# A change to a kernel

A Trainium2 kernel in Tile for eight cores. Each change is traced through the code before it is run; then its result is given, and at the end why.

## The inputs

From the reference program:

~~~python
kernel_name = 'mk_flamingo_gated_d1_seqx_r8_c07e05'
~~~

The reference program's inputs, by name, type and shape, before any split over the cores:

~~~text
x: bfloat16 [16, 56, 128]
ctx_1024: bfloat16 [16, 1500, 128]
g_xattn: bfloat16 [1]
g_ffn: bfloat16 [1]
L0_xattn_Wq: bfloat16 [128, 128]
L0_xattn_bq: bfloat16 [128]
L0_xattn_Wk: bfloat16 [128, 128]
L0_xattn_bk: bfloat16 [128]
L0_xattn_Wv: bfloat16 [128, 128]
L0_xattn_bv: bfloat16 [128]
L0_xattn_Wo: bfloat16 [128, 128]
L0_xattn_bo: bfloat16 [128]
L0_ffn_W1: bfloat16 [8, 128, 512]
L0_ffn_b1: bfloat16 [8, 512]
L0_ffn_W2: bfloat16 [8, 512, 128]
L0_ffn_b2: bfloat16 [8, 128]
L0_ffn_Wr: bfloat16 [128, 8]
L0_ffn_br: bfloat16 [8]
~~~

## The kernel

This version passes the check below.

~~~python
import ml_dtypes
import numpy as np
import concourse.tile as tile
from concourse import mybir
from concourse.libnrt import PhysicalAddress, get_dma_mask_from_physical, logical_to_physical_core_id
BF = mybir.dt.bfloat16
F32 = mybir.dt.float32
AF = mybir.ActivationFunctionType
ALU = mybir.AluOpType
AX = mybir.AxisListType
L, D, H, DK, E, HID = 56, 128, 16, 8, 8, 512
NB = 2
T = NB * L
EPS = 1e-5
def input_shard_spec():
    return {
        "x": (("core_a", "core_b", "hbm"), None, None),
        "ctx_1024": (("core_a", "core_b", "hbm"), None, None),
    }
def _spectral_rows():
    freq = np.concatenate([np.arange(29), np.arange(1, 28)])
    is_sin = np.arange(56) >= 29
    weight = np.where((freq == 0) | (freq == 28), 1.0, 2.0)
    return freq, is_sin, weight
def _tables():
    freq, is_sin, weight = _spectral_rows()
    n = np.arange(L)
    ang = 2 * np.pi * np.outer(n, freq) / L
    cos, sin = np.cos(ang), np.sin(ang)
    f1 = np.where(is_sin, -sin, cos)
    f2 = np.where(is_sin, cos, sin)
    fwd = np.zeros((128, 2, 128))
    icorr = np.zeros((128, NB, 2, L))
    sfwd = np.zeros((128, 2, 2, 128))
    iout = np.zeros((128, 2, T))
    edc = np.zeros((128, 128))
    for b in range(NB):
        r = slice(64 * b, 64 * b + 56)
        t = slice(L * b, L * b + L)
        fwd[t, 0, r], fwd[t, 1, r] = f1, f2
        icorr[r, b, 0] = (weight * cos).T / (L * DK)
        icorr[r, b, 1] = -(weight * sin).T / (L * DK)
        iout[r, 0, t] = (weight * cos).T / L
        iout[r, 1, t] = -(weight * sin).T / L
        edc[0, 64 * b] = L
        for j in range(2):
            m = min(32, L - 32 * j)
            sfwd[32 * b : 32 * b + m, j, 0, r] = f1[32 * j : 32 * j + m]
            sfwd[32 * b : 32 * b + m, j, 1, r] = f2[32 * j : 32 * j + m]
    eye = np.eye(128)
    cen = eye - 1.0 / 128
    ones = np.zeros((128, T))
    ones[0] = 1.0
    early = fwd.reshape(128, -1)
    late = np.concatenate(
        [
            icorr.reshape(128, -1),
            sfwd.reshape(128, -1),
            iout.reshape(128, -1),
            cen,
            eye,
            edc,
            ones,
        ],
        axis=1,
    )
    return early.astype(ml_dtypes.bfloat16), late.astype(ml_dtypes.bfloat16)
def kernel(tc: tile.TileContext, ins: dict, outs: list) -> None:
    nc = tc.nc
    out = outs[0]
    early_np, late_np = _tables()
    early_d = nc.inline_tensor(early_np, name="dft_early")
    late_d = nc.inline_tensor(late_np, name="dft_late")
    with (
        tc.sbuf_pool(name="w", bufs=1) as wp,
        tc.sbuf_pool(name="work", bufs=1) as sp,
        tc.psum_pool(name="ps", bufs=1) as pp,
    ):
        x = wp.tile([T, D], BF, name="x")
        ctx = wp.tile([T, D], BF, name="ctx")
        fwd = wp.tile([128, 2, 128], BF, name="fwd")
        late = wp.tile([128, late_np.shape[1]], BF, name="late")
        wq = wp.tile([128, D], BF, name="wq")
        wk = wp.tile([128, D], BF, name="wk")
        wv = wp.tile([128, D], BF, name="wv")
        wob = wp.tile([128, 2, D], BF, name="wob")
        wr = wp.tile([128, E], BF, name="wr")
        rows = wp.tile([128, 3, D], BF, name="rows")
        brow = wp.tile([128, E], BF, name="brow")
        b2row = wp.tile([128, E, D], BF, name="b2row")
        b1 = wp.tile([128, HID], BF, name="b1")
        gts = wp.tile([128, 2], BF, name="gts")
        w1 = wp.tile([128, E, HID], BF, name="w1")
        w2 = wp.tile([128, E, 4, D], BF, name="w2")
        negh = wp.tile([T, 1], F32, name="negh")
        nc.sync.dma_start(out=x[:], in_=ins["x"][:].rearrange("b l d -> (b l) d"))
        for b in range(NB):
            nc.scalar.dma_start(out=ctx[L * b : L * b + L, :], in_=ins["ctx_1024"][b, 0:L, :])
        nc.sync.dma_start(out=fwd[:], in_=early_d[:].rearrange("p (s r) -> p s r", s=2))
        nc.sync.dma_start(out=wk[:], in_=ins["L0_xattn_Wk"][:, :])
        nc.scalar.dma_start(out=wq[:], in_=ins["L0_xattn_Wq"][:, :])
        nc.sync.dma_start(out=late[:], in_=late_d[:, :])
        nc.sync.dma_start(out=wv[:], in_=ins["L0_xattn_Wv"][:, :])
        nc.sync.dma_start(out=wob[:, 0, :], in_=ins["L0_xattn_Wo"][:, :])
        w1v = ins["L0_ffn_W1"][:].rearrange("e d h -> d e h")
        w2v = ins["L0_ffn_W2"][:].rearrange("e (p c) d -> p e c d", c=4)
        for e0 in range(0, E, 4):
            nc.sync.dma_start(out=w1[:, e0 : e0 + 4, :], in_=w1v[:, e0 : e0 + 4, :])
            nc.sync.dma_start(out=w2[:, e0 : e0 + 4], in_=w2v[:, e0 : e0 + 4])
        land = nc.dram_tensor("land", [8, T, D], BF)
        blank = wp.tile([128, 7 * D], BF, name="blank")
        nc.vector.memset(blank[:], 0.0)
        nc.sync.dma_start(out=land[:].rearrange("r (q j) d -> (r q) (j d)", j=7), in_=blank[:])
        nc.gpsimd.memset(negh[:], -0.5)
        nc.gpsimd.memset(rows[:], 0.0)
        nc.gpsimd.memset(wob[:, 1, :], 0.0)
        nc.gpsimd.memset(b1[:], 0.0)
        nc.gpsimd.memset(brow[:], 0.0)
        nc.gpsimd.memset(b2row[:], 0.0)
        for i, n in enumerate(("L0_xattn_bq", "L0_xattn_bk", "L0_xattn_bv")):
            nc.gpsimd.dma_start(out=rows[0:1, i, :], in_=ins[n][:].unsqueeze(0))
        nc.gpsimd.dma_start(out=wob[0:1, 1, :], in_=ins["L0_xattn_bo"][:].unsqueeze(0))
        nc.gpsimd.dma_start(out=b1[0:E, :], in_=ins["L0_ffn_b1"][:, :])
        nc.gpsimd.dma_start(out=gts[:, 0:1], in_=ins["g_xattn"][:].unsqueeze(0).to_broadcast([128, 1]))
        nc.gpsimd.dma_start(out=gts[:, 1:2], in_=ins["g_ffn"][:].unsqueeze(0).to_broadcast([128, 1]))
        nc.gpsimd.dma_start(out=wr[:], in_=ins["L0_ffn_Wr"][:, :])
        nc.gpsimd.dma_start(out=brow[0:1, :], in_=ins["L0_ffn_br"][:].unsqueeze(0))
        nc.gpsimd.dma_start(out=b2row[0:1], in_=ins["L0_ffn_b2"][:].unsqueeze(0))
        o = 0
        def cut(width):
            nonlocal o
            o += width
            return late[:, o - width : o]
        icorr = cut(NB * 2 * L).rearrange("p (b c t) -> p b c t", b=NB, c=2)
        sfwd = cut(512).rearrange("p (j s r) -> p j s r", j=2, s=2)
        iout = cut(2 * T).rearrange("p (c t) -> p c t", c=2)
        cen_eye = late[:, o : o + 256]
        cut(128)
        eye = cut(128)
        edc = cut(128)
        ones = cut(T)
        def bank(tag, shape, dtype=F32, bufs=1):
            return pp.tile(shape, dtype, name=tag, tag=tag, bufs=bufs)
        st = sp.tile([T, 6], F32, name="st")
        mv = sp.tile([T, 2], F32, name="mv")
        ve = sp.tile([T, 1], F32, name="ve")
        rstd = sp.tile([T, 1], F32, name="rstd")
        xn = sp.tile([T, D], BF, name="xn")
        nc.vector.bn_stats(out=st[:], in_=x[:])
        nc.vector.bn_aggr(out=mv[:], in_=st[:])
        nc.vector.tensor_scalar(out=ve[:], in0=mv[:, 1:2], scalar1=EPS, scalar2=None, op0=ALU.add)
        nc.gpsimd.tensor_tensor(out=rstd[:], in0=ve[:], in1=negh[:], op=ALU.pow)
        nc.vector.tensor_scalar(
            out=xn[:], in0=x[:], scalar1=mv[:, 0:1], scalar2=rstd[:], op0=ALU.subtract, op1=ALU.mult
        )
        tg = sp.tile([128, 2], F32, name="tg")
        nc.scalar.activation(tg[:], gts[:], AF.Tanh)
        zk_p = bank("h", [128, 256], bufs=4)
        nc.tensor.matmul(zk_p[:], ctx[:], fwd[0:T].rearrange("p s r -> p (s r)"), start=True, stop=True)
        zk = sp.tile([128, 2, 128], BF, name="zk")
        nc.scalar.copy(zk[:].rearrange("p s r -> p (s r)"), zk_p[:])
        kv_p = bank("h", [128, 3, 128], bufs=4)
        for s in range(2):
            nc.tensor.matmul(kv_p[:, s, :], zk[:, s, :], wk[:], start=s == 0, stop=False)
            if s == 0:
                nc.tensor.matmul(kv_p[:, s, :], edc, rows[:, 1, :], start=False, stop=False)
        nc.tensor.matmul(kv_p[:, 2, :], zk[:, 0, :], wv[:], start=False, stop=False)
        nc.tensor.matmul(kv_p[:, 2, :], edc, rows[:, 2, :], start=False, stop=True)
        kv = sp.tile([128, 3, 128], BF, name="kv")
        nc.scalar.copy(kv[:], kv_p[:])
        zq_p = bank("h", [128, 128], bufs=4)
        nc.tensor.matmul(zq_p[:], xn[:], fwd[0:T, 0, :], start=True, stop=True)
        zq = sp.tile([128, 128], BF, name="zq")
        nc.scalar.copy(zq[:], zq_p[:])
        q_p = bank("h", [128, 128], bufs=4)
        nc.tensor.matmul(q_p[:], zq[:], wq[:], start=True, stop=False)
        nc.tensor.matmul(q_p[:], edc, rows[:, 0, :], start=False, stop=True)
        prod = sp.tile([128, 2, H, DK], F32, name="prod")
        nc.vector.tensor_tensor(
            out=prod[:].rearrange("p c h d -> p c (h d)"),
            in0=q_p[:].unsqueeze(1).to_broadcast([128, 2, 128]),
            in1=kv[:, 0:2, :],
            op=ALU.mult,
        )
        ps = sp.tile([128, 2, 32], BF, name="ps")
        nc.gpsimd.memset(ps[:], 0.0)
        with nc.allow_low_precision(reason="bf16 spectrum"):
            nc.vector.tensor_reduce(out=ps[:, :, 0:H], in_=prod[:], op=ALU.add, axis=AX.X)
        corr = bank("s", [64, L], bufs=2)
        for b in range(NB):
            for c in range(2):
                nc.tensor.matmul(
                    corr[32 * b : 32 * b + 32, :], ps[:, c, :], icorr[:, b, c, :], start=c == 0, stop=c == 1
                )
        nmax = sp.tile([64, 1], F32, name="nmax")
        top = sp.tile([64, 8], F32, name="top")
        ex = sp.tile([64, L], F32, name="ex")
        sm = sp.tile([64, L], F32, name="sm")
        ssum = sp.tile([64, 1], F32, name="ssum")
        srec = sp.tile([64, 1], F32, name="srec")
        sn = sp.tile([64, 64], BF, name="sn")
        st_ = sp.tile([128, 2, 32], BF, name="st_")
        nc.gpsimd.memset(sn[:], 0.0)
        nc.gpsimd.memset(st_[:], 0.0)
        nc.vector.tensor_reduce(out=nmax[:], in_=corr[:], op=ALU.max, axis=AX.X, negate=True)
        nc.vector.max(out=top[:], in_=corr[:])
        nc.scalar.activation(ex[:], corr[:], AF.Exp, bias=nmax[:])
        nc.vector.scalar_tensor_tensor(
            out=sm[:], in0=corr[:], scalar=top[:, 3:4], in1=ex[:], op0=ALU.is_ge, op1=ALU.mult, accum_out=ssum[:]
        )
        nc.vector.reciprocal(srec[:], ssum[:])
        nc.vector.tensor_scalar(out=sn[:, 0:L], in0=sm[:], scalar1=srec[:], scalar2=None, op0=ALU.mult)
        nc.vector.transpose(out=st_[0:64].rearrange("p j h -> p (j h)"), in_=sn[:])
        s_p = bank("s", [128, 2, H], bufs=2)
        for s in range(2):
            for j in range(2):
                nc.tensor.matmul(s_p[:, s, :], sfwd[:, j, s, :], st_[:, j, 0:H], start=s + j == 0, stop=s + j == 2)
        pv = sp.tile([128, 2, H, DK], BF, name="pv")
        for c in range(2):
            nc.vector.tensor_tensor(
                out=pv[:, c],
                in0=s_p[:, c].unsqueeze(2).to_broadcast([128, H, DK]),
                in1=kv[:, 2, :].rearrange("p (h d) -> p h d", h=H),
                op=ALU.mult,
            )
        ot_p = bank("s", [128, T], bufs=2)
        for c in range(2):
            nc.tensor.matmul(
                ot_p[:], pv[:, c].rearrange("p h d -> p (h d)"), iout[:, c, :], start=c == 0, stop=c == 1
            )
        ot = sp.tile([128, T], BF, name="ot")
        nc.scalar.activation(ot[:], ot_p[:], AF.Copy, scale=tg[:, 0:1])
        xt_p = bank("h", [128, T], BF, bufs=4)
        nc.tensor.transpose(xt_p[:], x[:], eye[0:T, 0:T])
        xt = sp.tile([128, T], BF, name="xt")
        nc.scalar.copy(xt[:], xt_p[:])
        wom = sp.tile([128, 2], F32, name="wom")
        nc.vector.tensor_reduce(out=wom[:], in_=wob[:], op=ALU.add, axis=AX.X)
        wcat = sp.tile([128, 2, 2, D], BF, name="wcat")
        for i in range(2):
            nc.vector.scalar_tensor_tensor(
                out=wcat[:, i, 0, :],
                in0=wom[:, i : i + 1].to_broadcast([128, D]),
                scalar=-1.0 / D,
                in1=wob[:, i, :],
                op0=ALU.mult,
                op1=ALU.add,
            )
        nc.gpsimd.tensor_copy(wcat[:, :, 1, :], wob[:])
        tgrow = sp.tile([128, T], BF, name="tgrow")
        nc.gpsimd.tensor_scalar(out=tgrow[:], in0=ones, scalar1=tg[:, 0:1], scalar2=None, op0=ALU.mult)
        x1_p = bank("s", [T, 2, D], bufs=2)
        x1f = x1_p[:].rearrange("p s d -> p (s d)")
        nc.tensor.matmul(x1f, xt[:], cen_eye, start=True, stop=False)
        nc.tensor.matmul(x1f, tgrow[:], wcat[:, 1].rearrange("p s d -> p (s d)"), start=False, stop=False)
        nc.tensor.matmul(x1f, ot[:], wcat[:, 0].rearrange("p s d -> p (s d)"), start=False, stop=True)
        x1c = sp.tile([T, D], F32, name="x1c")
        sq = sp.tile([T, D], F32, name="sq")
        ssq = sp.tile([T, 1], F32, name="ssq")
        v2 = sp.tile([T, 1], F32, name="v2")
        r2 = sp.tile([T, 1], F32, name="r2")
        x2n = sp.tile([T, D], BF, name="x2n")
        nc.scalar.activation(sq[:], x1_p[:, 0, :], AF.Square, accum_out=ssq[:])
        nc.vector.tensor_scalar(out=v2[:], in0=ssq[:], scalar1=1.0 / D, scalar2=EPS, op0=ALU.mult, op1=ALU.add)
        nc.gpsimd.tensor_tensor(out=r2[:], in0=v2[:], in1=negh[:], op=ALU.pow)
        nc.vector.tensor_scalar(out=x2n[:], in0=x1_p[:, 0, :], scalar1=r2[:], scalar2=None, op0=ALU.mult)
        acc = sp.tile([T, D], F32, name="acc")
        nc.scalar.copy(acc[:], x1_p[:, 1, :])
        xt2_p = bank("s", [128, T], BF, bufs=2)
        nc.tensor.transpose(xt2_p[:], x2n[:], eye[0:T, 0:T])
        xt2 = sp.tile([128, T], BF, name="xt2")
        nc.vector.tensor_copy(xt2[:], xt2_p[:])
        h_ps = []
        for e in range(E):
            h_p = bank("h", [128, 4, T], bufs=4)
            for c in range(4):
                nc.tensor.matmul(
                    h_p[:, c, :],
                    b1[:].rearrange("p (q c) -> p c q", c=4)[:, c, :],
                    eye[:, e : e + 1].to_broadcast([128, T]),
                    start=c == 0,
                    stop=False,
                )
            h_ps.append(h_p)
        lg = bank("s", [T, E], bufs=2)
        hs = []
        for e in range(E):
            for c in range(4):
                nc.tensor.matmul(
                    h_ps[e][:, c, :],
                    w1[:, e, :].rearrange("p (q c) -> p c q", c=4)[:, c, :],
                    xt2[:],
                    start=False,
                    stop=c == 3,
                )
            if e == 0:
                nc.tensor.matmul(lg[:], xt2[:], wr[:], start=True, stop=False)
                nc.tensor.matmul(lg[:], ones, brow[:], start=False, stop=True)
            h_s = sp.tile([128, 4, T], BF, name="h_s", bufs=3)
            nc.scalar.activation(h_s[:], h_ps[e][:], AF.Gelu)
            hs.append(h_s)
            if e == 0:
                t2 = sp.tile([T, 8], F32, name="t2")
                nmid = sp.tile([T, 1], F32, name="nmid")
                th = sp.tile([T, E], F32, name="th")
                mk = sp.tile([T, E], F32, name="mk")
                u = sp.tile([T, E], F32, name="u")
                us = sp.tile([T, 1], F32, name="us")
                ur = sp.tile([T, 1], F32, name="ur")
                wt = sp.tile([T, E], F32, name="wt")
                nc.vector.max(out=t2[:], in_=lg[:])
                nc.vector.tensor_scalar(
                    out=nmid[:], in0=t2[:, 0:1], scalar1=t2[:, 1:2], scalar2=-0.5, op0=ALU.add, op1=ALU.mult
                )
                nc.scalar.activation(th[:], lg[:], AF.Tanh, bias=nmid[:])
                nc.vector.tensor_scalar(out=mk[:], in0=lg[:], scalar1=t2[:, 1:2], scalar2=None, op0=ALU.is_ge)
                nc.vector.scalar_tensor_tensor(
                    out=u[:], in0=th[:], scalar=1.0, in1=mk[:], op0=ALU.add, op1=ALU.mult, accum_out=us[:]
                )
                nc.vector.reciprocal(ur[:], us[:])
                nc.vector.tensor_scalar(
                    out=wt[:], in0=u[:], scalar1=ur[:], scalar2=tg[0:T, 1:2], op0=ALU.mult, op1=ALU.mult
                )
        mine = sp.tile([128, D], BF, name="mine")
        nc.gpsimd.memset(mine[:], 0.0)
        for e in range(E):
            o_p = bank("o", [T, D], bufs=2)
            dst = o_p[:]
            nc.tensor.matmul(dst, ones, b2row[:, e, :], start=True, stop=False)
            for c in range(4):
                nc.tensor.matmul(dst, hs[e][:, c, :], w2[:, e, c, :], start=False, stop=c == 3)
            nc.vector.scalar_tensor_tensor(
                out=mine[0:T, :] if e == E - 1 else acc[:],
                in0=dst,
                scalar=wt[:, e : e + 1],
                in1=acc[:],
                op0=ALU.mult,
                op1=ALU.add,
            )
        with tc.collective(replica_groups=[list(range(8))], shared_outs=[land[:]], sems=1) as cc:
            (recv,) = cc.sems
            for arm in tc.SwitchCoreId([mybir.EngineType.Pool]):
                rank = arm.logical % 8
                base = arm.logical - rank
                total = 0
                for r in range(8):
                    src = logical_to_physical_core_id(base + r, arm.node_id_4)
                    dst = logical_to_physical_core_id(base, arm.node_id_4)
                    mask = get_dma_mask_from_physical(src, dst)
                    total += bin(mask).count("1")
                    if r == rank:
                        pa = PhysicalAddress.from_phys(dst, node_id=arm.node_id_4)
                        cc.remote_dma(
                            land[rank],
                            mine[0:T, :],
                            remote_sem=recv,
                            dma_engine_mask=mask,
                            pid=pa.pnc,
                            routing_id=pa.rid,
                        )
                if rank == 0:
                    cc.wait_inc(recv, total, acquire=[land[:]])
        nc.sync.dma_start(out=out[:].rearrange("(r b) l d -> r (b l) d", r=8), in_=land[:])
~~~

## The check

Each version is built for the chip and then run in the instruction-level simulator with its race detector on. The run must end, and the outputs must be finite and agree with the reference within bounds. A version can fail by a data race, a semaphore race, a deadlock, NaN or inf, wrong values, a read of memory that it has not written, or a refusal by the build. The simulator fills memory that was never written with NaN and refuses most reads of bytes that still belong to an earlier tile. Tile gives a tile its slot at its first write; tiles of one tag take their slots in the order in which the code first writes them, while other ready work may be reordered; a deadlock over slots is found when the kernel is built. The race detector takes semaphore waits and drains, with what follows from them, as order. Queue order serves between TensorE's matmuls and transposes, except in the row-tile case below; on another engine it does not order a compute instruction's write after an earlier compute instruction's read, whatever the distance. It also counts as data races, when nothing orders them, two engines on one PSUM bank and 32-partition quadrant, reads included; two matmuls from different row tiles of one tiling mode into one bank and quadrant; and two Pool instructions in which different Q7 cores both read or both write the same 16 partitions, the cores being counted from each operand's start partition. A wait on an engine's compute instruction covers its earlier compute instructions. Most reads of SBUF or PSUM bytes last written under another tensor's name are refused, padding included.

## Change 1, to the kernel above

~~~diff
--- before.py
+++ after.py
@@ -32,38 +32,26 @@
     fwd = np.zeros((128, 2, 128))
     icorr = np.zeros((128, NB, 2, L))
     sfwd = np.zeros((128, 2, 2, 128))
-    iout = np.zeros((128, 2, T))
-    edc = np.zeros((128, 128))
+    iout = np.zeros((128, NB, 2, L))
     for b in range(NB):
         r = slice(64 * b, 64 * b + 56)
         t = slice(L * b, L * b + L)
         fwd[t, 0, r], fwd[t, 1, r] = f1, f2
         icorr[r, b, 0] = (weight * cos).T / (L * DK)
         icorr[r, b, 1] = -(weight * sin).T / (L * DK)
-        iout[r, 0, t] = (weight * cos).T / L
-        iout[r, 1, t] = -(weight * sin).T / L
-        edc[0, 64 * b] = L
+        iout[r, b, 0] = (weight * cos).T / L
+        iout[r, b, 1] = -(weight * sin).T / L
         for j in range(2):
             m = min(32, L - 32 * j)
             sfwd[32 * b : 32 * b + m, j, 0, r] = f1[32 * j : 32 * j + m]
             sfwd[32 * b : 32 * b + m, j, 1, r] = f2[32 * j : 32 * j + m]
     eye = np.eye(128)
-    cen = eye - 1.0 / 128
-    ones = np.zeros((128, T))
-    ones[0] = 1.0
-    early = fwd.reshape(128, -1)
-    late = np.concatenate(
-        [
-            icorr.reshape(128, -1),
-            sfwd.reshape(128, -1),
-            iout.reshape(128, -1),
-            cen,
-            eye,
-            edc,
-            ones,
-        ],
-        axis=1,
-    )
+    hexp = np.zeros((128, 128))
+    for b in range(NB):
+        for h in range(H):
+            hexp[32 * b + h, DK * h : DK * h + DK] = 1.0
+    early = np.concatenate([fwd.reshape(128, -1), eye, eye - 1.0 / 128], axis=1)
+    late = np.concatenate([a.reshape(128, -1) for a in (icorr, sfwd, iout, hexp)], axis=1)
     return early.astype(ml_dtypes.bfloat16), late.astype(ml_dtypes.bfloat16)
 def kernel(tc: tile.TileContext, ins: dict, outs: list) -> None:
     nc = tc.nc
@@ -71,272 +59,15 @@
     early_np, late_np = _tables()
     early_d = nc.inline_tensor(early_np, name="dft_early")
     late_d = nc.inline_tensor(late_np, name="dft_late")
+    land = nc.dram_tensor("land", [8, T, D], BF)
     with (
         tc.sbuf_pool(name="w", bufs=1) as wp,
         tc.sbuf_pool(name="work", bufs=1) as sp,
         tc.psum_pool(name="ps", bufs=1) as pp,
     ):
-        x = wp.tile([T, D], BF, name="x")
-        ctx = wp.tile([T, D], BF, name="ctx")
-        fwd = wp.tile([128, 2, 128], BF, name="fwd")
-        late = wp.tile([128, late_np.shape[1]], BF, name="late")
-        wq = wp.tile([128, D], BF, name="wq")
-        wk = wp.tile([128, D], BF, name="wk")
-        wv = wp.tile([128, D], BF, name="wv")
-        wob = wp.tile([128, 2, D], BF, name="wob")
-        wr = wp.tile([128, E], BF, name="wr")
-        rows = wp.tile([128, 3, D], BF, name="rows")
-        brow = wp.tile([128, E], BF, name="brow")
-        b2row = wp.tile([128, E, D], BF, name="b2row")
-        b1 = wp.tile([128, HID], BF, name="b1")
-        gts = wp.tile([128, 2], BF, name="gts")
-        w1 = wp.tile([128, E, HID], BF, name="w1")
-        w2 = wp.tile([128, E, 4, D], BF, name="w2")
-        negh = wp.tile([T, 1], F32, name="negh")
-        nc.sync.dma_start(out=x[:], in_=ins["x"][:].rearrange("b l d -> (b l) d"))
-        for b in range(NB):
-            nc.scalar.dma_start(out=ctx[L * b : L * b + L, :], in_=ins["ctx_1024"][b, 0:L, :])
-        nc.sync.dma_start(out=fwd[:], in_=early_d[:].rearrange("p (s r) -> p s r", s=2))
-        nc.sync.dma_start(out=wk[:], in_=ins["L0_xattn_Wk"][:, :])
-        nc.scalar.dma_start(out=wq[:], in_=ins["L0_xattn_Wq"][:, :])
-        nc.sync.dma_start(out=late[:], in_=late_d[:, :])
-        nc.sync.dma_start(out=wv[:], in_=ins["L0_xattn_Wv"][:, :])
-        nc.sync.dma_start(out=wob[:, 0, :], in_=ins["L0_xattn_Wo"][:, :])
-        w1v = ins["L0_ffn_W1"][:].rearrange("e d h -> d e h")
-        w2v = ins["L0_ffn_W2"][:].rearrange("e (p c) d -> p e c d", c=4)
-        for e0 in range(0, E, 4):
-            nc.sync.dma_start(out=w1[:, e0 : e0 + 4, :], in_=w1v[:, e0 : e0 + 4, :])
-            nc.sync.dma_start(out=w2[:, e0 : e0 + 4], in_=w2v[:, e0 : e0 + 4])
-        land = nc.dram_tensor("land", [8, T, D], BF)
-        blank = wp.tile([128, 7 * D], BF, name="blank")
-        nc.vector.memset(blank[:], 0.0)
-        nc.sync.dma_start(out=land[:].rearrange("r (q j) d -> (r q) (j d)", j=7), in_=blank[:])
-        nc.gpsimd.memset(negh[:], -0.5)
-        nc.gpsimd.memset(rows[:], 0.0)
-        nc.gpsimd.memset(wob[:, 1, :], 0.0)
-        nc.gpsimd.memset(b1[:], 0.0)
-        nc.gpsimd.memset(brow[:], 0.0)
-        nc.gpsimd.memset(b2row[:], 0.0)
-        for i, n in enumerate(("L0_xattn_bq", "L0_xattn_bk", "L0_xattn_bv")):
-            nc.gpsimd.dma_start(out=rows[0:1, i, :], in_=ins[n][:].unsqueeze(0))
-        nc.gpsimd.dma_start(out=wob[0:1, 1, :], in_=ins["L0_xattn_bo"][:].unsqueeze(0))
-        nc.gpsimd.dma_start(out=b1[0:E, :], in_=ins["L0_ffn_b1"][:, :])
-        nc.gpsimd.dma_start(out=gts[:, 0:1], in_=ins["g_xattn"][:].unsqueeze(0).to_broadcast([128, 1]))
-        nc.gpsimd.dma_start(out=gts[:, 1:2], in_=ins["g_ffn"][:].unsqueeze(0).to_broadcast([128, 1]))
-        nc.gpsimd.dma_start(out=wr[:], in_=ins["L0_ffn_Wr"][:, :])
-        nc.gpsimd.dma_start(out=brow[0:1, :], in_=ins["L0_ffn_br"][:].unsqueeze(0))
-        nc.gpsimd.dma_start(out=b2row[0:1], in_=ins["L0_ffn_b2"][:].unsqueeze(0))
-        o = 0
-        def cut(width):
-            nonlocal o
-            o += width
-            return late[:, o - width : o]
-        icorr = cut(NB * 2 * L).rearrange("p (b c t) -> p b c t", b=NB, c=2)
-        sfwd = cut(512).rearrange("p (j s r) -> p j s r", j=2, s=2)
-        iout = cut(2 * T).rearrange("p (c t) -> p c t", c=2)
-        cen_eye = late[:, o : o + 256]
-        cut(128)
-        eye = cut(128)
-        edc = cut(128)
-        ones = cut(T)
-        def bank(tag, shape, dtype=F32, bufs=1):
-            return pp.tile(shape, dtype, name=tag, tag=tag, bufs=bufs)
-        st = sp.tile([T, 6], F32, name="st")
-        mv = sp.tile([T, 2], F32, name="mv")
-        ve = sp.tile([T, 1], F32, name="ve")
-        rstd = sp.tile([T, 1], F32, name="rstd")
-        xn = sp.tile([T, D], BF, name="xn")
-        nc.vector.bn_stats(out=st[:], in_=x[:])
-        nc.vector.bn_aggr(out=mv[:], in_=st[:])
-        nc.vector.tensor_scalar(out=ve[:], in0=mv[:, 1:2], scalar1=EPS, scalar2=None, op0=ALU.add)
-        nc.gpsimd.tensor_tensor(out=rstd[:], in0=ve[:], in1=negh[:], op=ALU.pow)
-        nc.vector.tensor_scalar(
-            out=xn[:], in0=x[:], scalar1=mv[:, 0:1], scalar2=rstd[:], op0=ALU.subtract, op1=ALU.mult
-        )
-        tg = sp.tile([128, 2], F32, name="tg")
-        nc.scalar.activation(tg[:], gts[:], AF.Tanh)
-        zk_p = bank("h", [128, 256], bufs=4)
-        nc.tensor.matmul(zk_p[:], ctx[:], fwd[0:T].rearrange("p s r -> p (s r)"), start=True, stop=True)
-        zk = sp.tile([128, 2, 128], BF, name="zk")
-        nc.scalar.copy(zk[:].rearrange("p s r -> p (s r)"), zk_p[:])
-        kv_p = bank("h", [128, 3, 128], bufs=4)
-        for s in range(2):
-            nc.tensor.matmul(kv_p[:, s, :], zk[:, s, :], wk[:], start=s == 0, stop=False)
-            if s == 0:
-                nc.tensor.matmul(kv_p[:, s, :], edc, rows[:, 1, :], start=False, stop=False)
-        nc.tensor.matmul(kv_p[:, 2, :], zk[:, 0, :], wv[:], start=False, stop=False)
-        nc.tensor.matmul(kv_p[:, 2, :], edc, rows[:, 2, :], start=False, stop=True)
-        kv = sp.tile([128, 3, 128], BF, name="kv")
-        nc.scalar.copy(kv[:], kv_p[:])
-        zq_p = bank("h", [128, 128], bufs=4)
-        nc.tensor.matmul(zq_p[:], xn[:], fwd[0:T, 0, :], start=True, stop=True)
-        zq = sp.tile([128, 128], BF, name="zq")
-        nc.scalar.copy(zq[:], zq_p[:])
-        q_p = bank("h", [128, 128], bufs=4)
-        nc.tensor.matmul(q_p[:], zq[:], wq[:], start=True, stop=False)
-        nc.tensor.matmul(q_p[:], edc, rows[:, 0, :], start=False, stop=True)
-        prod = sp.tile([128, 2, H, DK], F32, name="prod")
-        nc.vector.tensor_tensor(
-            out=prod[:].rearrange("p c h d -> p c (h d)"),
-            in0=q_p[:].unsqueeze(1).to_broadcast([128, 2, 128]),
-            in1=kv[:, 0:2, :],
-            op=ALU.mult,
-        )
-        ps = sp.tile([128, 2, 32], BF, name="ps")
-        nc.gpsimd.memset(ps[:], 0.0)
-        with nc.allow_low_precision(reason="bf16 spectrum"):
-            nc.vector.tensor_reduce(out=ps[:, :, 0:H], in_=prod[:], op=ALU.add, axis=AX.X)
-        corr = bank("s", [64, L], bufs=2)
-        for b in range(NB):
-            for c in range(2):
-                nc.tensor.matmul(
-                    corr[32 * b : 32 * b + 32, :], ps[:, c, :], icorr[:, b, c, :], start=c == 0, stop=c == 1
-                )
-        nmax = sp.tile([64, 1], F32, name="nmax")
-        top = sp.tile([64, 8], F32, name="top")
-        ex = sp.tile([64, L], F32, name="ex")
-        sm = sp.tile([64, L], F32, name="sm")
-        ssum = sp.tile([64, 1], F32, name="ssum")
-        srec = sp.tile([64, 1], F32, name="srec")
-        sn = sp.tile([64, 64], BF, name="sn")
-        st_ = sp.tile([128, 2, 32], BF, name="st_")
-        nc.gpsimd.memset(sn[:], 0.0)
-        nc.gpsimd.memset(st_[:], 0.0)
-        nc.vector.tensor_reduce(out=nmax[:], in_=corr[:], op=ALU.max, axis=AX.X, negate=True)
-        nc.vector.max(out=top[:], in_=corr[:])
-        nc.scalar.activation(ex[:], corr[:], AF.Exp, bias=nmax[:])
-        nc.vector.scalar_tensor_tensor(
-            out=sm[:], in0=corr[:], scalar=top[:, 3:4], in1=ex[:], op0=ALU.is_ge, op1=ALU.mult, accum_out=ssum[:]
-        )
-        nc.vector.reciprocal(srec[:], ssum[:])
-        nc.vector.tensor_scalar(out=sn[:, 0:L], in0=sm[:], scalar1=srec[:], scalar2=None, op0=ALU.mult)
-        nc.vector.transpose(out=st_[0:64].rearrange("p j h -> p (j h)"), in_=sn[:])
-        s_p = bank("s", [128, 2, H], bufs=2)
-        for s in range(2):
-            for j in range(2):
-                nc.tensor.matmul(s_p[:, s, :], sfwd[:, j, s, :], st_[:, j, 0:H], start=s + j == 0, stop=s + j == 2)
-        pv = sp.tile([128, 2, H, DK], BF, name="pv")
-        for c in range(2):
-            nc.vector.tensor_tensor(
-                out=pv[:, c],
-                in0=s_p[:, c].unsqueeze(2).to_broadcast([128, H, DK]),
-                in1=kv[:, 2, :].rearrange("p (h d) -> p h d", h=H),
-                op=ALU.mult,
-            )
-        ot_p = bank("s", [128, T], bufs=2)
-        for c in range(2):
-            nc.tensor.matmul(
-                ot_p[:], pv[:, c].rearrange("p h d -> p (h d)"), iout[:, c, :], start=c == 0, stop=c == 1
-            )
-        ot = sp.tile([128, T], BF, name="ot")
-        nc.scalar.activation(ot[:], ot_p[:], AF.Copy, scale=tg[:, 0:1])
-        xt_p = bank("h", [128, T], BF, bufs=4)
-        nc.tensor.transpose(xt_p[:], x[:], eye[0:T, 0:T])
-        xt = sp.tile([128, T], BF, name="xt")
-        nc.scalar.copy(xt[:], xt_p[:])
-        wom = sp.tile([128, 2], F32, name="wom")
-        nc.vector.tensor_reduce(out=wom[:], in_=wob[:], op=ALU.add, axis=AX.X)
-        wcat = sp.tile([128, 2, 2, D], BF, name="wcat")
-        for i in range(2):
-            nc.vector.scalar_tensor_tensor(
-                out=wcat[:, i, 0, :],
-                in0=wom[:, i : i + 1].to_broadcast([128, D]),
-                scalar=-1.0 / D,
-                in1=wob[:, i, :],
-                op0=ALU.mult,
-                op1=ALU.add,
-            )
-        nc.gpsimd.tensor_copy(wcat[:, :, 1, :], wob[:])
-        tgrow = sp.tile([128, T], BF, name="tgrow")
-        nc.gpsimd.tensor_scalar(out=tgrow[:], in0=ones, scalar1=tg[:, 0:1], scalar2=None, op0=ALU.mult)
-        x1_p = bank("s", [T, 2, D], bufs=2)
-        x1f = x1_p[:].rearrange("p s d -> p (s d)")
-        nc.tensor.matmul(x1f, xt[:], cen_eye, start=True, stop=False)
-        nc.tensor.matmul(x1f, tgrow[:], wcat[:, 1].rearrange("p s d -> p (s d)"), start=False, stop=False)
-        nc.tensor.matmul(x1f, ot[:], wcat[:, 0].rearrange("p s d -> p (s d)"), start=False, stop=True)
-        x1c = sp.tile([T, D], F32, name="x1c")
-        sq = sp.tile([T, D], F32, name="sq")
-        ssq = sp.tile([T, 1], F32, name="ssq")
-        v2 = sp.tile([T, 1], F32, name="v2")
-        r2 = sp.tile([T, 1], F32, name="r2")
-        x2n = sp.tile([T, D], BF, name="x2n")
-        nc.scalar.activation(sq[:], x1_p[:, 0, :], AF.Square, accum_out=ssq[:])
-        nc.vector.tensor_scalar(out=v2[:], in0=ssq[:], scalar1=1.0 / D, scalar2=EPS, op0=ALU.mult, op1=ALU.add)
-        nc.gpsimd.tensor_tensor(out=r2[:], in0=v2[:], in1=negh[:], op=ALU.pow)
-        nc.vector.tensor_scalar(out=x2n[:], in0=x1_p[:, 0, :], scalar1=r2[:], scalar2=None, op0=ALU.mult)
-        acc = sp.tile([T, D], F32, name="acc")
-        nc.scalar.copy(acc[:], x1_p[:, 1, :])
-        xt2_p = bank("s", [128, T], BF, bufs=2)
-        nc.tensor.transpose(xt2_p[:], x2n[:], eye[0:T, 0:T])
-        xt2 = sp.tile([128, T], BF, name="xt2")
-        nc.vector.tensor_copy(xt2[:], xt2_p[:])
-        h_ps = []
-        for e in range(E):
-            h_p = bank("h", [128, 4, T], bufs=4)
-            for c in range(4):
-                nc.tensor.matmul(
-                    h_p[:, c, :],
-                    b1[:].rearrange("p (q c) -> p c q", c=4)[:, c, :],
-                    eye[:, e : e + 1].to_broadcast([128, T]),
-                    start=c == 0,
-                    stop=False,
-                )
-            h_ps.append(h_p)
-        lg = bank("s", [T, E], bufs=2)
-        hs = []
-        for e in range(E):
-            for c in range(4):
-                nc.tensor.matmul(
-                    h_ps[e][:, c, :],
-                    w1[:, e, :].rearrange("p (q c) -> p c q", c=4)[:, c, :],
-                    xt2[:],
-                    start=False,
-                    stop=c == 3,
-                )
-            if e == 0:
-                nc.tensor.matmul(lg[:], xt2[:], wr[:], start=True, stop=False)
-                nc.tensor.matmul(lg[:], ones, brow[:], start=False, stop=True)
-            h_s = sp.tile([128, 4, T], BF, name="h_s", bufs=3)
-            nc.scalar.activation(h_s[:], h_ps[e][:], AF.Gelu)
-            hs.append(h_s)
-            if e == 0:
-                t2 = sp.tile([T, 8], F32, name="t2")
-                nmid = sp.tile([T, 1], F32, name="nmid")
-                th = sp.tile([T, E], F32, name="th")
-                mk = sp.tile([T, E], F32, name="mk")
-                u = sp.tile([T, E], F32, name="u")
-                us = sp.tile([T, 1], F32, name="us")
-                ur = sp.tile([T, 1], F32, name="ur")
-                wt = sp.tile([T, E], F32, name="wt")
-                nc.vector.max(out=t2[:], in_=lg[:])
-                nc.vector.tensor_scalar(
-                    out=nmid[:], in0=t2[:, 0:1], scalar1=t2[:, 1:2], scalar2=-0.5, op0=ALU.add, op1=ALU.mult
-                )
-                nc.scalar.activation(th[:], lg[:], AF.Tanh, bias=nmid[:])
-                nc.vector.tensor_scalar(out=mk[:], in0=lg[:], scalar1=t2[:, 1:2], scalar2=None, op0=ALU.is_ge)
-                nc.vector.scalar_tensor_tensor(
-                    out=u[:], in0=th[:], scalar=1.0, in1=mk[:], op0=ALU.add, op1=ALU.mult, accum_out=us[:]
-                )
-                nc.vector.reciprocal(ur[:], us[:])
-                nc.vector.tensor_scalar(
-                    out=wt[:], in0=u[:], scalar1=ur[:], scalar2=tg[0:T, 1:2], op0=ALU.mult, op1=ALU.mult
-                )
         mine = sp.tile([128, D], BF, name="mine")
-        nc.gpsimd.memset(mine[:], 0.0)
-        for e in range(E):
-            o_p = bank("o", [T, D], bufs=2)
-            dst = o_p[:]
-            nc.tensor.matmul(dst, ones, b2row[:, e, :], start=True, stop=False)
-            for c in range(4):
-                nc.tensor.matmul(dst, hs[e][:, c, :], w2[:, e, c, :], start=False, stop=c == 3)
-            nc.vector.scalar_tensor_tensor(
-                out=mine[0:T, :] if e == E - 1 else acc[:],
-                in0=dst,
-                scalar=wt[:, e : e + 1],
-                in1=acc[:],
-                op0=ALU.mult,
-                op1=ALU.add,
-            )
+        with tc.manual_schedule():
+            _body(tc, ins, wp, sp, pp, early_d, late_d, land, mine)
         with tc.collective(replica_groups=[list(range(8))], shared_outs=[land[:]], sems=1) as cc:
             (recv,) = cc.sems
             for arm in tc.SwitchCoreId([mybir.EngineType.Pool]):
@@ -361,3 +92,308 @@
                 if rank == 0:
                     cc.wait_inc(recv, total, acquire=[land[:]])
         nc.sync.dma_start(out=out[:].rearrange("(r b) l d -> r (b l) d", r=8), in_=land[:])
+def _body(tc, ins, wp, sp, pp, early_d, late_d, land, mine):
+    nc = tc.nc
+    x = wp.tile([T, D], BF, name="x")
+    ctx = wp.tile([T, D], BF, name="ctx")
+    early = wp.tile([128, 512], BF, name="early")
+    late = wp.tile([128, 1088], BF, name="late")
+    wq = wp.tile([128, D], BF, name="wq")
+    wk = wp.tile([128, D], BF, name="wk")
+    wv = wp.tile([128, D], BF, name="wv")
+    wo = wp.tile([128, D], BF, name="wo")
+    wr = wp.tile([128, E], BF, name="wr")
+    bqk = [wp.tile([128, D], BF, name=f"bias{i}") for i in range(3)]
+    boc = wp.tile([128, 1], BF, name="boc")
+    brow = wp.tile([128, E], BF, name="brow")
+    b2 = wp.tile([128, D], BF, name="b2")
+    b1 = wp.tile([128, HID], BF, name="b1")
+    gx = wp.tile([128, 1], BF, name="gx")
+    gf = wp.tile([128, 1], BF, name="gf")
+    w1 = [wp.tile([128, 2, HID], BF, name=f"w1_{i}") for i in range(4)]
+    w2 = [wp.tile([128, 2, 4, D], BF, name=f"w2_{i}") for i in range(4)]
+    edc = wp.tile([128, 128], BF, name="edc")
+    bmask = wp.tile([128, NB], BF, name="bmask")
+    tiny = wp.tile([128, 2], F32, name="tiny")
+    epsc = wp.tile([128, 2], BF, name="epsc")
+    blank = wp.tile([128, 7 * D], BF, name="blank")
+    ps = sp.tile([128, 2, 32], BF, name="ps")
+    sn = sp.tile([64, 64], BF, name="sn")
+    bsum = sp.tile([128, NB], F32, name="bsum")
+    st_ = sp.tile([128, 2, 32], BF, name="st_")
+    fwd = early[:, 0:256].rearrange("p (s r) -> p s r", s=2)
+    eye = early[:, 256:384]
+    cen = early[:, 384:512]
+    icorr = late[:, 0:224].rearrange("p (b c t) -> p b c t", b=NB, c=2)
+    sfwd = late[:, 224:736].rearrange("p (j s r) -> p j s r", j=2, s=2)
+    iout = late[:, 736:960].rearrange("p (b c t) -> p b c t", b=NB, c=2)
+    nc.gpsimd.dma_start(out=x[:], in_=ins["x"][:].rearrange("b l d -> (b l) d"))
+    nc.sync.dma_start(out=early[:], in_=early_d[:, :])
+    nc.scalar.dma_start(out=ctx[:], in_=ins["ctx_1024"][:, 0:L, :])
+    nc.gpsimd.dma_start(out=wq[:], in_=ins["L0_xattn_Wq"][:, :])
+    nc.sync.dma_start(out=wk[:], in_=ins["L0_xattn_Wk"][:, :])
+    nc.scalar.dma_start(out=wv[:], in_=ins["L0_xattn_Wv"][:, :])
+    nc.sync.dma_start(out=late[:], in_=late_d[:, :])
+    nc.sync.dma_start(out=wo[:], in_=ins["L0_xattn_Wo"][:, :])
+    negh = wp.tile([T, 1], F32, name="negh")
+    nc.vector.memset(tiny[:], 0.0)
+    nc.vector.memset(negh[:], -0.5)
+    for i in (1, 0, 2):
+        nc.vector.memset(bqk[i][:], 0.0)
+    nc.gpsimd.dma_start(out=bqk[1][0:1, :], in_=ins["L0_xattn_bk"][:].unsqueeze(0))
+    nc.gpsimd.dma_start(out=bqk[0][0:1, :], in_=ins["L0_xattn_bq"][:].unsqueeze(0))
+    nc.gpsimd.dma_start(out=gx[:], in_=ins["g_xattn"][:].unsqueeze(0).to_broadcast([128, 1]))
+    nc.vector.memset(epsc[:], 0.0)
+    nc.vector.memset(epsc[0:1, 0:1], np.float64(0.0240478515625))
+    nc.vector.memset(epsc[0:1, 1:2], np.float64(0.0264892578125))
+    nc.vector.memset(blank[:], 0.0)
+    nc.vector.memset(edc[:], 0.0)
+    nc.vector.memset(edc[0:1, 0:128:64], float(L))
+    nc.vector.memset(b1[:], 0.0)
+    nc.vector.memset(b2[:], 0.0)
+    nc.vector.memset(brow[:], 0.0)
+    nc.vector.memset(bmask[:], 0.0)
+    for b in range(NB):
+        nc.vector.memset(bmask[32 * b : 32 * b + 32, b : b + 1], 1.0)
+    nc.vector.memset(ps[:], 0.0)
+    nc.vector.memset(sn[:], 0.0)
+    nc.vector.memset(bsum[:], 0.0)
+    nc.vector.memset(st_[:], 0.0)
+    scrap = sp.tile([128, 2], F32, name="scrap")
+    nc.scalar.activation(scrap[:, 0:1], tiny[:, 0:1], AF.Exp)
+    w1v = ins["L0_ffn_W1"][:].rearrange("e d h -> d e h")
+    w2v = ins["L0_ffn_W2"][:].rearrange("e (p c) d -> p e c d", c=4)
+    for i in range(4):
+        nc.sync.dma_start(out=w1[i][:], in_=w1v[:, 2 * i : 2 * i + 2, :])
+        nc.sync.dma_start(out=w2[i][:], in_=w2v[:, 2 * i : 2 * i + 2])
+    nc.sync.dma_start(out=land[:].rearrange("r (q j) d -> (r q) (j d)", j=7), in_=blank[:])
+    def bank(tag, shape, dtype=F32, bufs=1):
+        return pp.tile(shape, dtype, name=tag, tag=tag, bufs=bufs)
+    xt_p = bank("h", [128, T], BF, bufs=4)
+    nc.tensor.transpose(xt_p[:], x[:], eye[0:T, 0:T])
+    zk_p = bank("h", [128, 256], bufs=4)
+    nc.tensor.matmul(zk_p[:], ctx[:], early[0:T, 0:256], start=True, stop=True)
+    wqc_p = bank("h", [128, D], bufs=4)
+    nc.tensor.matmul(wqc_p[:], cen, wq[:], start=True, stop=True)
+    st = sp.tile([T, 6], F32, name="st")
+    mv = sp.tile([T, 2], F32, name="mv")
+    ve = sp.tile([T, 1], F32, name="ve")
+    rstd = sp.tile([T, 1], F32, name="rstd")
+    nc.vector.bn_stats(out=st[:], in_=x[:])
+    nc.vector.bn_aggr(out=mv[:], in_=st[:])
+    nc.vector.tensor_scalar(out=ve[:], in0=mv[:, 1:2], scalar1=EPS, scalar2=None, op0=ALU.add)
+    nc.gpsimd.tensor_tensor(out=rstd[:], in0=ve[:], in1=negh[:], op=ALU.pow)
+    nc.gpsimd.dma_start(out=b1[0:E, :], in_=ins["L0_ffn_b1"][:, :])
+    nc.gpsimd.dma_start(out=boc[:], in_=ins["L0_xattn_bo"][:].unsqueeze(1))
+    nc.gpsimd.dma_start(out=bqk[2][0:1, :], in_=ins["L0_xattn_bv"][:].unsqueeze(0))
+    nc.gpsimd.dma_start(out=gf[:], in_=ins["g_ffn"][:].unsqueeze(0).to_broadcast([128, 1]))
+    nc.gpsimd.dma_start(out=wr[:], in_=ins["L0_ffn_Wr"][:, :])
+    nc.gpsimd.dma_start(out=brow[0:1, :], in_=ins["L0_ffn_br"][:].unsqueeze(0))
+    nc.gpsimd.dma_start(out=b2[0:E, :], in_=ins["L0_ffn_b2"][:, :])
+    xt = sp.tile([128, T], BF, name="xt")
+    nc.scalar.copy(xt[:], xt_p[:])
+    wqc = sp.tile([128, D], BF, name="wqc")
+    nc.vector.tensor_copy(wqc[:], wqc_p[:])
+    zk = sp.tile([128, 2, 128], BF, name="zk")
+    nc.scalar.copy(zk[:].rearrange("p s r -> p (s r)"), zk_p[:])
+    y_p = bank("s", [T, D], bufs=3)
+    nc.tensor.matmul(y_p[:], xt[:], wqc[:], start=True, stop=True)
+    yn = sp.tile([T, D], BF, name="yn")
+    nc.vector.tensor_scalar(out=yn[:], in0=y_p[:], scalar1=rstd[:], scalar2=None, op0=ALU.mult)
+    kv_p = bank("h", [128, 2, 128], bufs=4)
+    for s in range(2):
+        nc.tensor.matmul(kv_p[:, s, :], zk[:, s, :], wk[:], start=s == 0, stop=False)
+    nc.tensor.matmul(kv_p[:, 0, :], edc[:], bqk[1][:], start=False, stop=True)
+    kv = sp.tile([128, 2, 128], BF, name="kv")
+    nc.scalar.copy(kv[:], kv_p[:])
+    q_p = bank("s", [128, 128], bufs=3)
+    nc.tensor.matmul(q_p[:], fwd[0:T, 0, :], yn[:], start=True, stop=False)
+    nc.tensor.matmul(q_p[:], edc[:], bqk[0][:], start=False, stop=True)
+    h_ps = [bank("h", [128, 4, T], bufs=4)]
+    def warm(n, w=128):
+        flat = h_ps[0][:].rearrange("p c t -> p (c t)")
+        for _ in range(n):
+            nc.tensor.matmul(flat[:, 0:w], eye, early[:, 0:w], start=True, stop=True)
+    def prefill(e):
+        for c in range(4):
+            nc.tensor.matmul(
+                h_ps[e][:, c, :],
+                b1[:].rearrange("p (q c) -> p c q", c=4)[:, c, :],
+                eye[:, e : e + 1].to_broadcast([128, T]),
+                start=c == 0,
+                stop=False,
+            )
+    prod = sp.tile([128, 2, H, DK], F32, name="prod")
+    nc.vector.tensor_tensor(
+        out=prod[:].rearrange("p c h d -> p c (h d)"),
+        in0=q_p[:].unsqueeze(1).to_broadcast([128, 2, 128]),
+        in1=kv[:],
+        op=ALU.mult,
+    )
+    with nc.allow_low_precision(reason="bf16 spectrum"):
+        nc.vector.tensor_reduce(out=ps[:, :, 0:H], in_=prod[:], op=ALU.add, axis=AX.X)
+    tgx = sp.tile([128, 1], F32, name="tgx")
+    nc.scalar.activation(tgx[:], gx[:], AF.Tanh)
+    hexp = sp.tile([128, D], F32, name="hexp")
+    nc.scalar.copy(hexp[:], late[:, 960:1088])
+    wof = sp.tile([128, D], F32, name="wof")
+    wom = sp.tile([128, 1], F32, name="wom")
+    nc.scalar.activation(wof[:], wo[:], AF.Copy, scale=-1.0 / D, accum_out=wom[:])
+    warm(4)
+    corr = [bank("s", [64, L], bufs=3) for _ in range(2)]
+    for k in range(2):
+        for b in range(NB):
+            for c in range(2):
+                nc.tensor.matmul(
+                    corr[k][32 * b : 32 * b + 32, :], ps[:, c, :], icorr[:, b, c, :], start=c == 0, stop=c == 1
+                )
+    av_p = bank("p", [128, D])
+    nc.tensor.matmul(av_p[:], zk[:, 0, :], wv[:], start=True, stop=False)
+    nc.tensor.matmul(av_p[:], edc[:], bqk[2][:], start=False, stop=True)
+    woc = sp.tile([128, D], BF, name="woc")
+    nc.vector.tensor_scalar(out=woc[:], in0=wo[:], scalar1=wom[:], scalar2=None, op0=ALU.add)
+    nmax = sp.tile([64, 1], F32, name="nmax")
+    top = sp.tile([64, 8], F32, name="top")
+    ex = sp.tile([64, L], F32, name="ex")
+    ssum = sp.tile([64, 1], F32, name="ssum")
+    nc.vector.tensor_reduce(out=nmax[:], in_=corr[0][:], op=ALU.max, axis=AX.X, negate=True)
+    nc.scalar.activation(ex[:], corr[1][:], AF.Exp, bias=nmax[:])
+    nc.vector.max(out=top[:], in_=corr[0][:])
+    nc.vector.scalar_tensor_tensor(
+        out=sn[:, 0:L], in0=corr[0][:], scalar=top[:, 3:4], in1=ex[:], op0=ALU.is_ge, op1=ALU.mult,
+        accum_out=ssum[:],
+    )
+    nc.vector.transpose(out=st_[0:64].rearrange("p j h -> p (j h)"), in_=sn[:])
+    nc.vector.tensor_scalar(out=bsum[0:64, :], in0=bmask[0:64, :], scalar1=ssum[:], scalar2=None, op0=ALU.mult)
+    av = sp.tile([128, D], BF, name="av")
+    nc.scalar.activation(scrap[:, 1:2], tiny[:, 1:2], AF.Gelu)
+    nc.scalar.activation(av[:], av_p[:], AF.Copy, scale=tgx[:])
+    tgf = sp.tile([128, 1], F32, name="tgf")
+    nc.scalar.activation(tgf[:], gf[:], AF.Tanh)
+    tgbo = sp.tile([128, 1], BF, name="tgbo")
+    nc.gpsimd.tensor_scalar(out=tgbo[:], in0=boc[:], scalar1=tgx[:], scalar2=None, op0=ALU.mult)
+    for e in range(1, 4):
+        h_ps.append(bank("h", [128, 4, T], bufs=4))
+    prefill(1)
+    prefill(2)
+    s_p = bank("s", [128, 2, H], bufs=3)
+    for s in range(2):
+        for j in range(2):
+            nc.tensor.matmul(s_p[:, s, :], sfwd[:, j, s, :], st_[:, j, 0:H], start=s + j == 0, stop=s + j == 2)
+    sum_p = bank("s", [128, NB], bufs=3)
+    nc.tensor.matmul(sum_p[:], hexp[:], bsum[:], start=True, stop=True)
+    pv = sp.tile([128, 2, H, DK], BF, name="pv")
+    for c in range(2):
+        nc.vector.tensor_tensor(
+            out=pv[:, c],
+            in0=s_p[:, c].unsqueeze(2).to_broadcast([128, H, DK]),
+            in1=av[:].rearrange("p (h d) -> p h d", h=H),
+            op=ALU.mult,
+        )
+    rs = sp.tile([128, NB], F32, name="rs")
+    nc.vector.reciprocal(rs[:], sum_p[:])
+    tgb = tgbo[:].to_broadcast([128, T])
+    prefill(3)
+    x1p = bank("p", [T, D])
+    nc.tensor.matmul(x1p[:], xt[:], eye, start=True, stop=False)
+    nc.tensor.matmul(x1p[:], tgb, eye, start=False, stop=False)
+    ot_p = [bank("s", [128, L], bufs=3) for _ in range(NB)]
+    for b in range(NB):
+        for c in range(2):
+            nc.tensor.matmul(
+                ot_p[b][:], pv[:, c].rearrange("p h d -> p (h d)"), iout[:, b, c, :], start=c == 0, stop=c == 1
+            )
+    x1c = bank("s", [T, D + 2], bufs=3)
+    nc.tensor.matmul(x1c[:, 0:D], xt[:], cen, start=True, stop=False)
+    nc.tensor.matmul(x1c[:, D : D + 2], eye[:, 0:1].to_broadcast([128, T]), epsc[:], start=False, stop=False)
+    nc.tensor.matmul(x1c[:, 0:D], tgb, cen, start=False, stop=False)
+    ot = sp.tile([128, T], BF, name="ot")
+    nc.scalar.activation(ot[:, 0:L], ot_p[0][:], AF.Copy, scale=rs[:, 0:1])
+    nc.vector.tensor_scalar(out=ot[:, L:T], in0=ot_p[1][:], scalar1=rs[:, 1:2], scalar2=None, op0=ALU.mult)
+    nc.tensor.matmul(x1c[:, 0:D], ot[:], woc[:], start=False, stop=True)
+    x1t = bank("s", [D, T], bufs=3)
+    nc.tensor.matmul(x1t[:], cen, xt[:], start=True, stop=False)
+    nc.tensor.matmul(x1t[:], cen, tgb, start=False, stop=False)
+    nc.tensor.matmul(x1t[:], woc[:], ot[:], start=False, stop=True)
+    nc.tensor.matmul(x1p[:], ot[:], wo[:], start=False, stop=True)
+    sq = sp.tile([T, D + 2], F32, name="sq")
+    ssq = sp.tile([T, 1], F32, name="ssq")
+    r2 = sp.tile([T, 1], BF, name="r2")
+    x1s = sp.tile([D, T], F32, name="x1s")
+    xt2 = sp.tile([D, T], BF, name="xt2")
+    nc.scalar.activation(sq[:], x1c[:], AF.Square, scale=float(D) ** -0.5, accum_out=ssq[:])
+    nc.scalar.copy(x1s[:], x1t[:])
+    nc.gpsimd.tensor_tensor(out=r2[:], in0=ssq[:], in1=negh[:], op=ALU.pow)
+    prefill(0)
+    rb = bank("s", [128, T], bufs=3)
+    nc.tensor.matmul(rb[:], r2[:].to_broadcast([T, 128]), eye[0:T, 0:T], start=True, stop=True)
+    nc.vector.tensor_tensor(out=xt2[:], in0=rb[:], in1=x1s[:], op=ALU.mult)
+    hs = {}
+    def hidden(e):
+        for c in range(4):
+            nc.tensor.matmul(
+                h_ps[e][:, c, :],
+                w1[e // 2][:, e % 2, :].rearrange("p (q c) -> p c q", c=4)[:, c, :],
+                xt2[:],
+                start=False,
+                stop=c == 3,
+            )
+    def gelu(e):
+        hs[e] = sp.tile([128, 4, T], BF, name="h_s", tag="h_s", bufs=3)
+        nc.scalar.activation(hs[e][:], h_ps[e][:], AF.Gelu)
+    acc = sp.tile([T, D], F32, name="acc")
+    nc.vector.memset(mine[:], 0.0)
+    def expert_out(e):
+        o_p = bank("s", [T, D], bufs=3)
+        nc.tensor.matmul(o_p[:], eye[:, e : e + 1].to_broadcast([128, T]), b2[:], start=True, stop=False)
+        for c in range(4):
+            nc.tensor.matmul(o_p[:], hs[e][:, c, :], w2[e // 2][:, e % 2, c, :], start=False, stop=c == 3)
+        nc.vector.scalar_tensor_tensor(
+            out=mine[0:T, :] if e == E - 1 else acc[:],
+            in0=o_p[:],
+            scalar=wt[:, e : e + 1],
+            in1=x1p[:] if e == 0 else acc[:],
+            op0=ALU.mult,
+            op1=ALU.add,
+        )
+    hidden(0)
+    lg = bank("s", [T, E], bufs=3)
+    nc.tensor.matmul(lg[:], xt2[:], wr[:], start=True, stop=False)
+    nc.tensor.matmul(lg[:], eye[:, 0:1].to_broadcast([128, T]), brow[:], start=False, stop=True)
+    gelu(0)
+    lgs = sp.tile([T, E], F32, name="lgs")
+    t2 = sp.tile([T, 8], F32, name="t2")
+    nmid = sp.tile([T, 1], F32, name="nmid")
+    th = sp.tile([T, E], F32, name="th")
+    mk = sp.tile([T, E], F32, name="mk")
+    u = sp.tile([T, E], F32, name="u")
+    us = sp.tile([T, 1], F32, name="us")
+    ur = sp.tile([T, 1], F32, name="ur")
+    wt = sp.tile([T, E], F32, name="wt")
+    nc.vector.tensor_copy(lgs[:], lg[:])
+    nc.vector.max(out=t2[:], in_=lgs[:])
+    nc.vector.tensor_scalar(
+        out=nmid[:], in0=t2[:, 0:1], scalar1=t2[:, 1:2], scalar2=-0.5, op0=ALU.add, op1=ALU.mult
+    )
+    nc.vector.tensor_scalar(out=mk[:], in0=lgs[:], scalar1=t2[:, 1:2], scalar2=None, op0=ALU.is_ge)
+    hidden(1)
+    gelu(1)
+    nc.scalar.activation(th[:], lgs[:], AF.Tanh, bias=nmid[:])
+    nc.vector.scalar_tensor_tensor(
+        out=u[:], in0=th[:], scalar=1.0, in1=mk[:], op0=ALU.add, op1=ALU.mult, accum_out=us[:]
+    )
+    nc.vector.reciprocal(ur[:], us[:])
+    nc.vector.tensor_scalar(
+        out=wt[:], in0=u[:], scalar1=ur[:], scalar2=tgf[0:T, :], op0=ALU.mult, op1=ALU.mult
+    )
+    hidden(2)
+    gelu(2)
+    hidden(3)
+    for e in range(E):
+        if e + 4 < E:
+            h_ps.append(bank("h", [128, 4, T], bufs=4))
+            prefill(e + 4)
+            hidden(e + 4)
+        expert_out(e)
+        if e + 3 < E:
+            gelu(e + 3)
~~~

### Trace

1. Hunks in the diff's order.
- `_tables`: `iout` becomes [128, NB, 2, L]; `edc` and `ones` leave; `hexp` [128,128] arrives. `early` is fwd, eye, cen; `late` is icorr, sfwd, iout, hexp.
- `kernel`: `land` moves up, `mine` is allocated first, and the body moves into `_body` under `tc.manual_schedule()`. The collective is unchanged.
- `_body` loads and memsets: new tiles `early`, `bqk`, `boc`, `b2`, `edc`, `bmask`, `epsc`, `bsum`; w1 and w2 become four tiles each; most memsets go to VectorE.
- `_body` attention: PSUM tags "h" (4), "s" (3), "p" (1); Wq is pre-centred, corr is computed twice, normalisation is deferred to `rs`.
- `_body` output side: `x1p`, `x1c`, `x1t`, `rb`, then the expert loop with `in1=x1p[:] if e == 0 else acc[:]`.

2. Table offsets. `early` has 256+128+128 = 512 columns, matching `early[:, 256:384]` and `early[:, 384:512]`. `late` has 224+512+224+128 = 1088, and the cuts at 224, 736 and 960 match. No index leaves its tile.

3. Are constants complete before use? `edc` is zeroed, then `edc[0:1, 0:128:64]` sets columns 0 and 64 to L, the old two entries. `bqk[i]`, `b1`, `b2` and `brow` are zeroed in full before their DMAs fill some rows. `bmask` sets 32-row blocks at partitions 0 and 32. `st_[64:128]` and `bsum[64:128]` stay zero. Nothing unwritten is read.

4. DMA shapes. `ctx[:]` is [112,128] and its source `[:, 0:L, :]` is [2,56,128]: 14336 elements on each side, in the same order. Whether the builder wants equal ranks is not visible, so nothing is concluded. `boc` takes [128,1] from `unsqueeze(1)`.

5. Banks: 4+3+1 = 8, each tile at most one 2 KiB bank. `h_ps` is 4×112×4 = 1792 B; `x1c` is 130×4 = 520 B.

6. Can "h" deadlock? First writes go xt_p, zk_p, wqc_p, kv_p, then h_ps[0] by `warm(4)` after the xt copy. prefill(1), (2), (3) take the slots of zk_p, wqc_p and kv_p, whose copies come earlier. In the loop, e=0 needs gelu(0), e=1 gelu(1), e=2 gelu(2), and e=3 needs gelu(3), issued at the end of trip 0. All precede in program order, so no cycle.

7. Tag "s": y_p, q_p, corr0; corr1 takes y_p's slot after yn; s_p takes q_p's after prod; sum_p takes corr1's after ex; ot_p[0] takes corr0's after sn; ot_p[1] takes s_p's after pv; x1c takes sum_p's after rs. Next x1t follows the ot_p[0] read, rb the ot_p[1] read, lg the sq read, o_p(0) the x1s copy, o_p(1) the xt2 write, o_p(2) the lgs copy. Each release is issued before its request. Tag "p": x1p follows the `av` read of av_p. `h_s` with 3 slots: gelu(3) follows expert_out(0), gelu(4) follows expert_out(1). No cycle here either.

8. Do ScalarE and VectorE meet in one bank? `ex` reads corr[1] while VectorE reads corr[0], separate slots. `sq` reads x1c, `x1s` reads x1t. The two corr batches go to quadrants 0 and 1 with full K. No conflict between engines is found.

9. Accumulation flags. `kv_p[:, 1, :]` starts with start=False after the s=0 matmul cleared the bank, so it overwrites. `x1c[:, D : D + 2]` does likewise after `x1c[:, 0:D]`. `prefill(0)` begins with start=True at c=0, so the warm data is cleared or overwritten. The values match a fresh group.

10. Attention algebra. `wqc` is cen·Wq, y_p is x·cen·Wq, and scaling by `rstd` gives LN(x)·Wq. `sum_p[hd, b]` picks ssum[32b+h] through `hexp`. Rows 16 to 31 of each block have corr 0, hence ssum 56, finite, and hexp weights them zero. `ot` is divided by that sum per batch, and `av` already carries tanh(g). The result equals the old `ot`.

11. Second norm. 0.0240478515625² + 0.0264892578125² is about 0.00128, divided by 128 about 1e-5, so `ssq` is variance plus EPS. `woc` is Wo less its row mean. `rb[m, t]` is r2[t], and `xt2` multiplies PSUM `rb` by SBUF `x1s`: one PSUM tensor. bf16 `r2` costs under half a percent.

12. Expert output, e=0. `o_p = bank("s", ...)` is PSUM and is `in0=o_p[:]`. `in1=x1p[:] if e == 0 else acc[:]` takes `x1p = bank("p", [T, D])`, also PSUM. Both are [112,128] tensor streams; `wt[:, 0:1]` is a pointer scalar and does not count. Is that legal for VectorE? The Trainium skill's PSUM page says a VectorE instruction may take at most one tensor input from PSUM, and given two, trn2 reads the second as zeros and reports no error. The exceptions it lists are pointer scalars and the MATCH_VALUE_LOAD pairs, and `scalar_tensor_tensor` is neither.

13. Could another line carry x1 into the result? The removed code had `nc.scalar.copy(acc[:], x1_p[:, 1, :])`, which put it in SBUF first; no such copy of x1p remains. The only reader of x1p is this instruction. With the second input as zeros, acc after e=0 is wt·o_p(0) alone. Trips 1 to 7 add to SBUF `acc`, which is legal, but the residual x plus gated attention is gone from every token. `mine` is finite and far from the reference.

14. Other PSUM readers: `prod` has q_p with SBUF `kv`; `pv` has s_p with `av`; `sn` has corr[0] with `ex`; `ot` has one tensor. No second instance is found. GpSimd operands (`rstd`, `tgbo`, `r2`) all lie in SBUF.

15. Weighing. Slots, flags and algebra close. The fault met on every schedule is `in1=x1p[:]` beside `in0=o_p[:]`. A builder that checks this rule would refuse the kernel instead, and one that ignores it would let the sum through; neither is visible. By the stated chip behaviour the residual reads as zero, so the forecast is wrong values, with a build refusal as the near alternative.

Verdict before the run: it gives wrong values (chance of passing: 36 in 100).

### Result

The version was refused by the build.

~~~text
AssertionError: scalar_tensor_tensor: in0 and in1 cannot both be in PSUM; an instruction reads at most one non-scalar input from PSUM (copy one to SBUF first)
~~~

## Trying a fix

Step 12 found this fault. The message's `scalar_tensor_tensor` is the expert-0 call in `expert_out`; its in0 is `o_p[:]` (tag "s") and its in1 is `x1p[:]` (tag "p"), both in PSUM. The repair restores a copy of the residual to SBUF `acc` first. Step 14 holds: no other call pairs two PSUM tensors.

~~~diff
--- before.py
+++ after.py
@@ -343,4 +343,5 @@
         nc.scalar.activation(hs[e][:], h_ps[e][:], AF.Gelu)
     acc = sp.tile([T, D], F32, name="acc")
+    nc.scalar.copy(acc[:], x1p[:])
     nc.vector.memset(mine[:], 0.0)
     def expert_out(e):
@@ -353,5 +354,5 @@
             in0=o_p[:],
             scalar=wt[:, e : e + 1],
-            in1=x1p[:] if e == 0 else acc[:],
+            in1=acc[:],
             op0=ALU.mult,
             op1=ALU.add,
~~~

Every expert update now reads one PSUM tensor, `o_p`, and SBUF `acc`. The copy follows the last matmul into `x1p` and precedes expert 0, and nothing later requests tag "p", so it adds no slot cycle. No tile or bank is added. The build had already traced the body up to expert 0. What remains is a fault that only the run can show: a race under the manual schedule, or accuracy after the bf16 `r2` and the altered norms. Chance of passing: 82 in 100.

The patched version passed the check.

The pass confirms that the one PSUM pair was the only fault the check finds; the patched version was not run on a chip. The patch cures the fault for the check and gives up only the direct read of `x1p` at expert 0. The forecast's "What remains is a fault that only the run can show" is false: the build had still to place the later trips and the collective, and it is the build that finds a slot deadlock.

## Why change 1 failed

The rule that decides the case is in the message: one instruction reads at most one non-scalar input from PSUM. The Trainium skill's PSUM page states the same limit for VectorE's tensor inputs, and the builder asserts it when the call is made. Before the change, `nc.scalar.copy(acc[:], x1_p[:, 1, :])` protected these lines: every trip then read the residual from SBUF.

On a chip. The build refuses this version, so no program exists and nothing reaches a chip.

The trace in hindsight. Steps 12 and 13 found the right instruction and the right rule; the consequence drawn in steps 13 and 15 was wrong. Step 15 said of a builder that checks the rule and of one that ignores it that "neither is visible", and ranked wrong values above refusal, on the skill page's statement that the chip reports no error. That statement concerns a program that has been built. Both memory spaces are fixed when the call is made, and the stated check lists a refusal by the build among the ways to fail, so a refusal deserved at least equal weight; the message shows that it comes before any value. The printed code also hinted at the rule: the old kernel copied `x1_p[:, 1, :]` to SBUF before its expert loop.

Step 7 is right: with three slots in tag "s", lg follows x1c, o_p(0) follows x1t, o_p(1) follows rb and o_p(2) follows lg. Its finding of no cycle stands, and the patched version keeps that order.

To carry over. When a change feeds a PSUM tile straight to a VectorE instruction, check whether the other tensor input is also in PSUM, for every branch of a conditional operand. Forecast a build refusal for such a pair.
